# A change to a kernel

A Trainium2 kernel in Tile for eight cores. Each change is traced through the code before it is run; then its result is given, and at the end why.

## The inputs

From the reference program:

~~~python
kernel_name = 'mk_xattn_seq_d1_seqx_r2_07db13'
_drawn_inputs = setup_float32
def setup_float32(seed: int=0):
    np.random.seed(seed)
    _w = jnp.asarray
    def _rec_inputs():
        import jax
        import jax.numpy as jnp
        _rk = jax.random.key(0)
        x = -7.109e-05 + 0.9999 * jax.random.normal(jax.random.fold_in(_rk, 1), (8, 224, 512), jnp.float32)
        _lenS = 224 - jax.random.randint(jax.random.fold_in(_rk, 7), (8,), 0, max(1, 224 // 4) + 1, jnp.int32)
        _lenS2 = 750 - jax.random.randint(jax.random.fold_in(_rk, 8), (8,), 0, max(1, 750 // 4) + 1, jnp.int32)
        _ctx_1024P = jax.random.normal(jax.random.fold_in(_rk, 11), (8, 16, 512), jnp.float32)
        _ctx_1024c = jax.random.dirichlet(jax.random.fold_in(_rk, 511), 0.3 * jnp.ones((16,), jnp.float32), (8, 750))
        _ctx_1024t = jnp.einsum('bsk,bkd->bsd', _ctx_1024c, _ctx_1024P)
        _ctx_1024t = _ctx_1024t * jax.lax.rsqrt(jnp.mean(jnp.square(_ctx_1024t)) + 1e-12) * 0.953939
        ctx_1024 = -5.72187e-05 + 0.999849 * (_ctx_1024t + 0.3 * jax.random.normal(jax.random.fold_in(_rk, 611), (8, 750, 512), jnp.float32))
        return (x, ctx_1024)
    x, ctx_1024 = _rec_inputs()
    def _L0_xattn_setup():
        import jax, jax.numpy as jnp
        import numpy as np
        TOPK = 10
        NUM_HEADS = 16
        key = jax.random.key(0)
        ks = jax.random.split(key, 8)
        B, N, S, D = (32, 1024, 1024, 512)
        sc = 1.0 / np.sqrt(D)
        return {'base_hidden': jax.random.normal(ks[0], (B, N, D), jnp.float32), 'scaffold_hidden': jax.random.normal(ks[1], (B, S, D), jnp.float32), 'in_proj_w': jax.random.normal(ks[2], (3 * D, D), jnp.float32) * sc, 'in_proj_b': jax.random.normal(ks[3], (3 * D,), jnp.float32) * 0.02, 'out_w': jax.random.normal(ks[4], (D, D), jnp.float32) * sc, 'out_b': jax.random.normal(ks[5], (D,), jnp.float32) * 0.02, 'score_w': jax.random.normal(ks[6], (1, D), jnp.float32) * sc, 'score_b': jax.random.normal(ks[7], (1,), jnp.float32) * 0.02}
    _L0_xattn_all = _L0_xattn_setup()
    _L0_xattn_in = {k: v for k, v in _L0_xattn_all.items() if k in ('in_proj_w', 'in_proj_b', 'out_w', 'out_b', 'score_w', 'score_b')}
    del _L0_xattn_all
    return {'x': x, 'ctx_1024': ctx_1024, 'L0_xattn_in_proj_w': _L0_xattn_in['in_proj_w'], 'L0_xattn_in_proj_b': _L0_xattn_in['in_proj_b'], 'L0_xattn_out_w': _L0_xattn_in['out_w'], 'L0_xattn_out_b': _L0_xattn_in['out_b'], 'L0_xattn_score_w': _L0_xattn_in['score_w'], 'L0_xattn_score_b': _L0_xattn_in['score_b']}
def setup_float32(seed=0):
    import zlib
    import numpy as np
    out = dict(_drawn_inputs(seed))
    spreads = {}
    factors = {'L0_xattn_in_proj_b': 8.0, 'L0_xattn_out_b': 8.0}
    for name, (base, spread) in spreads.items():
        noise = np.random.default_rng([zlib.crc32(name.encode()), seed]).standard_normal(out[name].shape)
        drawn = base * np.exp(spread * noise) if base else spread * noise
        out[name] = jnp.asarray(drawn.astype(out[name].dtype))
    for name, factor in factors.items():
        out[name] = (out[name] * factor).astype(out[name].dtype)
    return out
def setup_inputs():
    return {k: jnp.asarray(v).astype(jnp.bfloat16) for k, v in setup_float32(0).items()}
~~~

## The kernel

This version passes the check below.

~~~python
import numpy as np
import concourse.bass as bass
import concourse.tile as tile
from concourse import mybir
BF = mybir.dt.bfloat16
F32 = mybir.dt.float32
U32 = mybir.dt.uint32
I32 = mybir.dt.int32
ALU = mybir.AluOpType
ACTF = mybir.ActivationFunctionType
AX = mybir.AxisListType
ET = mybir.EngineType
B, N, D, S, H, DH, K = 8, 224, 512, 750, 16, 32, 10
NT = 112
NC, KC = 6, 125
LIMIT = 1e17
def input_shard_spec():
    eight = ("core_a", "core_b", "hbm")
    return {"ctx_1024": (eight, None, None), "L0_xattn_out_w": (("core_a", "core_b"), "hbm")}
def kernel(tc, ins, outs):
    nc = tc.nc
    x, ctx = ins["x"], ins["ctx_1024"]
    w_in, b_in = ins["L0_xattn_in_proj_w"], ins["L0_xattn_in_proj_b"]
    w_out, b_out = ins["L0_xattn_out_w"], ins["L0_xattn_out_b"]
    w_sc = ins["L0_xattn_score_w"]
    out = outs[0]
    outf = out[:, :, :].rearrange("b n d -> (b n) d")
    scale = float(1.0 / np.sqrt(np.float32(DH)))
    v, a, pe, gp, sp = nc.vector, nc.scalar, nc.tensor, nc.gpsimd, nc.sync
    vcopy, acopy = v.tensor_copy, a.copy
    with tc.sbuf_pool(name="sb", bufs=1) as sb, tc.psum_pool(name="ps", bufs=8) as pp, tc.manual_schedule(
        engines={ET.PE, ET.DVE, ET.Activation, ET.SP, ET.Pool}
    ):
        def bank(shape, dt=F32, name="bank"):
            return pp.tile(shape, dt, name=name, tag="bank")
        x_sb = sb.tile([NT, 2, D], BF, name="x_sb")
        wq_sb = sb.tile([128, 4, D], BF, name="wq_sb")
        wv_sb = sb.tile([128, 256], BF, name="wv_sb")
        wo_sb = sb.tile([128, 256], BF, name="wo_sb")
        wk_sb = sb.tile([128, 4, D], BF, name="wk_sb")
        c_sb = sb.tile([KC, NC, D], BF, name="c_sb")
        ws_row = sb.tile([128, D], BF, name="ws_row")
        b12 = sb.tile([128, 128], BF, name="b12")
        bo_row = sb.tile([128, D], BF, name="bo_row")
        zt = sb.tile([128, 512], BF, name="zt")
        ident = sb.tile([128, 128], BF, name="ident")
        v.memset(b12[:], 0.0)
        v.memset(zt[:], 0.0)
        v.memset(ident[:], 0.0)
        gp.memset(ws_row[:], 0.0)
        onehot = sb.tile([NT, 2, 128], BF, name="onehot")
        gp.memset(onehot[:], 0.0)
        gp.dma_start(out=wo_sb[:], in_=w_out[:, :])
        gp.dma_start(out=b12[0:12, :], in_=b_in[:].rearrange("(o d) -> o d", o=12))
        v.memset(bo_row[:], 0.0)
        pid = sp.partition_id()
        c_d = ctx[0, :, :].rearrange("(k p) d -> p k d", p=KC)
        wk_d = w_in[D : 2 * D, :].rearrange("(c p) d -> p c d", p=128)
        x_d = x[bass.ds(pid, 1), :, :].rearrange("b (t p) d -> p (b t) d", p=NT)
        a.dma_start(out=c_sb[:, 0:2, :], in_=c_d[:, 0:2, :])
        a.dma_start(out=ws_row[0:1, :], in_=w_sc[:, :])
        for t in range(2):
            sp.dma_start(out=x_sb[:, t, :], in_=x_d[:, t, :])
        wq_d = w_in[0:D, :].rearrange("(c p) d -> p c d", p=128)
        for i in range(2):
            sp.dma_start(out=wq_sb[:, 2 * i : 2 * i + 2, :], in_=wq_d[:, 2 * i : 2 * i + 2, :])
        sp.dma_start(out=wv_sb[:], in_=w_in[bass.ds((pid // 2) * 128 + 2 * D, 128), bass.ds((pid % 2) * 256, 256)])
        sp.dma_start(out=c_sb[:, 2:3, :], in_=c_d[:, 2:3, :])
        sp.dma_start(out=c_sb[:, 3:5, :], in_=c_d[:, 3:5, :])
        sp.dma_start(out=wk_sb[:, 0:2, :], in_=wk_d[:, 0:2, :])
        sp.dma_start(out=c_sb[:, 5:6, :], in_=c_d[:, 5:6, :])
        sp.dma_start(out=wk_sb[:, 2:4, :], in_=wk_d[:, 2:4, :])
        xf = x[:, :, :].rearrange("b n d -> (b n) d")
        ones = sb.tile([1, 128], BF, name="ones")
        v.memset(ones[:], 1.0)
        onesb = sb.tile([128, 128], BF, name="onesb")
        v.memset(onesb[:], 1.0)
        oT = [sb.tile([128, 2, 128], BF, name=f"oT{h}") for h in range(2)]
        for h in range(2):
            v.memset(oT[h][:], 0.0)
        thr = sb.tile([NT, 2, N], F32, name="thr")
        v.memset(thr[:], -1e-37)
        seg = sb.tile([80, 7], F32, name="seg")
        v.memset(seg[:], float(N))
        hm = sb.tile([128, 4, K], F32, name="hm")
        v.memset(hm[:], 0.0)
        for j in range(4):
            v.memset(hm[32 * j : 32 * j + 32, j, :], scale)
        sel = sb.tile([128, 12, 40], BF, name="sel")
        v.memset(sel[:], 0.0)
        junk0 = sb.tile([1, 1], BF, name="junk0")
        a.activation(junk0[:], ones[:, 0:1], ACTF.Exp)
        gp.affine_select(out=ident[:], in_=ident[:], compare_op=ALU.not_equal, fill=1.0, base=0,
                         pattern=[[-1, 128]], channel_multiplier=1)
        identf = sb.tile([NT, NT], F32, name="identf")
        vcopy(identf[:], ident[:NT, :NT])
        for t in range(2):
            gp.affine_select(out=thr[:, t, :], in_=thr[:, t, :], compare_op=ALU.is_gt, fill=0.0, base=t * NT,
                             pattern=[[-1, N]], channel_multiplier=1)
        iota10 = sb.tile([NT, K], F32, name="iota10")
        gp.iota(iota10[:], pattern=[[1, K]], base=0, channel_multiplier=0, allow_small_or_imprecise_dtypes=True)
        rowid = sb.tile([NT, 2], BF, name="rowid")
        gp.iota(rowid[:], pattern=[[NT, 2]], base=0, channel_multiplier=1, allow_small_or_imprecise_dtypes=True)
        gp.affine_select(out=sel[:], in_=sel[:], compare_op=ALU.not_equal, fill=1.0, base=0,
                         pattern=[[-1, 12], [0, 40]], channel_multiplier=1)
        gp.affine_select(out=seg[:], in_=seg[:], compare_op=ALU.is_ge, fill=0.0, base=0,
                         pattern=[[-10, 7]], channel_multiplier=1)
        gp.dma_start(out=bo_row[0:1, :], in_=b_out[:].rearrange("(o d) -> o d", o=1))
        boff = sb.tile([80, 1], F32, name="boff")
        idx_b = sb.tile([80, 1], BF, name="idx_b")
        idx_i = sb.tile([70, 1], U32, name="idx_i")
        gate = sb.tile([1, 8], BF, name="gate")
        gate2 = sb.tile([1, 8], BF, name="gate2")
        def dummy(n, width=512):
            wt = bank([128, 512], name="warm")
            for _ in range(n):
                pe.matmul(wt[:, :width], lhsT=zt[:, 0:128], rhs=zt[:, :width], start=True, stop=True)
        def t_group(src, k, r):
            ps = bank([128, 4, 128], BF, name="tps")
            for c in range(4):
                pe.transpose(ps[:, c, :r], src[:r, k, c * 128 : (c + 1) * 128], ident[:r, :r])
            return ps
        cT = sb.tile([128, 4, S + 3], BF, name="cT")
        v.memset(cT[:, :, S : S + 3], 0.0)
        def c_group(k, eng):
            ps = t_group(c_sb, k, KC)
            eng(cT[:, :, k * KC : (k + 1) * KC], ps[:, :, :KC])
        wvo = sb.tile([128, 2, 2, 128], BF, name="wvo")
        wqT = sb.tile([128, 4, D], BF, name="wqT")
        w2T = sb.tile([128, 8, 2, 2, 128], BF, name="w2T")
        idx_mine = sb.tile([K, 1], F32, name="idx_mine")
        idx_all = sb.tile([80, 1], F32, name="idx_all")
        rows_all = sb.tile([80, D], BF, name="rows_all")
        mine = sb.tile([K, D], BF, name="mine")
        with tc.collective(replica_groups=[list(range(8))],
                           shared_outs=[idx_all[:], rows_all[:], w2T[:]], sems=3) as cc:
            dummy(5)
            dummy(1, 256)
            wps = bank([NT, D], name="wps")
            pe.matmul(wps[:], lhsT=onesb[:, :NT], rhs=ws_row[:], start=True, stop=True)
            c_group(0, acopy)
            c_group(1, acopy)
            dummy(1, 128)
            sval = sb.tile([NT, 2], F32, name="sval")
            rank = sb.tile([NT, 2, 2], F32, name="rank")
            less = sb.tile([NT, 2, K], F32, name="less")
            for t in range(2):
                junk = sb.tile([NT, D], F32, name=f"junka{t}")
                v.scalar_tensor_tensor(out=junk[:], in0=x_sb[:, t, :], scalar=1.0, in1=wps[:], op0=ALU.mult,
                                       op1=ALU.mult, accum_out=sval[:, t : t + 1])
            def wq_group(g, eng):
                ps = t_group(wq_sb, g, 128)
                eng(wqT[:, :, g * 128 : (g + 1) * 128], ps[:])
            for half in range(2):
                srow = bank([NT, NT], name="srow")
                pe.transpose(srow[:], sval[:, half : half + 1].to_broadcast([NT, NT]), identf[:])
                for t in range(2):
                    junk = sb.tile([NT, NT], F32, name=f"junkb{half}{t}")
                    v.scalar_tensor_tensor(out=junk[:], in0=srow[:], scalar=sval[:, t : t + 1],
                                           in1=thr[:, t, half * NT : (half + 1) * NT],
                                           op0=ALU.subtract, op1=ALU.is_gt, accum_out=rank[:, half, t : t + 1])
                if half == 0:
                    gp.tensor_tensor(out=less[:], in0=iota10[:].unsqueeze(1).to_broadcast([NT, 2, K]),
                                     in1=rank[:, 0, :].unsqueeze(2).to_broadcast([NT, 2, K]), op=ALU.subtract)
                    wq_group(0, acopy)
            wq_group(1, acopy)
            wq_group(2, acopy)
            v.tensor_tensor(out=onehot[:, :, :K], in0=less[:],
                            in1=rank[:, 1, :].unsqueeze(2).to_broadcast([NT, 2, K]), op=ALU.is_equal)
            wq_group(3, vcopy)
            pv = bank([128, 2, 2, 128], BF, name="pv")
            for i, src in enumerate((wv_sb, wo_sb)):
                for c in range(2):
                    pe.transpose(pv[:, i, c, :], src[:, c * 128 : (c + 1) * 128], ident[:])
            c_group(2, acopy)
            qps = [bank([128, 2, K], name="qps") for _ in range(2)]
            for h in range(2):
                pe.matmul(qps[h][:], lhsT=b12[:], rhs=sel[:, 2 * h : 2 * h + 2, :K], start=True, stop=False)
            xs_ps = bank([128, 4, K], name="xs_ps")
            for c in range(4):
                for t in range(2):
                    pe.matmul(xs_ps[:, c, :], lhsT=x_sb[:, t, c * 128 : (c + 1) * 128], rhs=onehot[:, t, :K],
                              start=(t == 0), stop=(t == 1))
            xsT = sb.tile([128, 4, K], BF, name="xsT")
            vcopy(xsT[:], xs_ps[:])
            ips = bank([K, 1], name="ips")
            for t in range(2):
                pe.matmul(ips[:], lhsT=onehot[:, t, :K], rhs=rowid[:, t : t + 1], start=(t == 0), stop=(t == 1))
            vcopy(idx_mine[:], ips[:])
            vcopy(wvo[:], pv[:])
            c_group(3, acopy)
            qbd = sb.tile([128, 4, 4, K], BF, name="qbd")
            for h in range(2):
                for gg in range(2):
                    g = 2 * h + gg
                    for c in range(4):
                        pe.matmul(qps[h][:, gg, :], lhsT=wqT[:, c, g * 128 : (g + 1) * 128], rhs=xsT[:, c, :],
                                  start=False, stop=(gg == 1 and c == 3))
                v.tensor_tensor(out=qbd[:, 2 * h : 2 * h + 2, :, :],
                                in0=qps[h][:].unsqueeze(2).to_broadcast([128, 2, 4, K]),
                                in1=hm[:].unsqueeze(1).to_broadcast([128, 2, 4, K]), op=ALU.mult)
            qk = sb.tile([128, 4, 160], BF, name="qk")
            tp4 = t_group(c_sb, 4, KC)
            def keyed(h):
                for i in range(2):
                    kps = bank([128, 2, 80], name="kps")
                    for c in (2 * i, 2 * i + 1):
                        for gg in range(2):
                            g = 2 * h + gg
                            pe.matmul(kps[:, c % 2, gg * 40 : gg * 40 + 40], lhsT=wk_sb[:, g, c * 128 : (c + 1) * 128],
                                      rhs=qbd[:, g, :, :], start=True, stop=True)
                    (vcopy if i == 0 else acopy)(qk[:, 2 * i : 2 * i + 2, h * 80 : h * 80 + 80], kps[:])
            keyed(0)
            acopy(cT[:, :, 4 * KC : 5 * KC], tp4[:, :, :KC])
            i0 = cc.remote_dma_broadcast_einops(idx_all[:], idx_mine[:], remote_sem=cc.sems[0],
                                                repeat="R q f -> S (R q) f")
            i1 = cc.remote_dma_broadcast_einops(w2T[:], wvo[:], remote_sem=cc.sems[1],
                                                repeat="R p i c f -> S p R i c f")
            gp.memset(gate[:], 0.0)
            sp.dma_start(out=gate2[:], in_=gate[:])
            sp.dma_start(out=outf[N:, :], in_=xf[N:, :], cond=(pid == 0))
            def seen(*tiles):
                for t in tiles:
                    sp.value_load(t.bitcast(I32))
            seen(wk_sb[0:1, 0, 0:2], c_sb[0:1, 5, 0:2], wk_sb[0:1, 2, 0:2], wo_sb[0:1, 0:2], b12[0:1, 0:2],
                 bo_row[0:1, 0:2], gate2[0:1, 0:2])
            c_group(5, vcopy)
            def open_project(fps, i):
                pe.matmul(fps[i][:].rearrange("p a b -> p (a b)"), lhsT=onesb[:],
                          rhs=bo_row[:, i * 256 : (i + 1) * 256], start=True, stop=False)
            fps = [bank([128, 2, 128], name="fps") for _ in range(2)]
            for i in range(2):
                open_project(fps, i)
            nots = sb.tile([NT, 2], F32, name="nots")
            xm = sb.tile([NT, 2, D], BF, name="xm")
            own = [sb.tile([NT, D], BF, name=f"own{t}") for t in range(2)]
            ohT = sb.tile([K, 2, NT], BF, name="ohT")
            gp.tensor_tensor(out=nots[:], in0=rank[:, 0, :], in1=rank[:, 1, :], op=ALU.add)
            gp.tensor_scalar(out=nots[:], in0=nots[:], scalar1=float(K), scalar2=None, op0=ALU.is_ge)
            for t in range(2):
                gp.tensor_scalar(out=xm[:, t, :], in0=x_sb[:, t, :], scalar1=nots[:, t : t + 1], scalar2=None,
                                 op0=ALU.mult)
            def logits(h, between={}):
                t = bank([128, NC, 80], name="Lt")
                for k in range(NC):
                    if k in between:
                        between[k]()
                    for c in range(4):
                        pe.matmul(t[:, k, :], lhsT=cT[:, c, k * KC : k * KC + 128],
                                  rhs=qk[:, c, h * 80 : (h + 1) * 80], start=(k == 0 and c == 0),
                                  stop=(k == NC - 1 and c == 3))
                return t
            pT = sb.tile([KC, NC, 160], BF, name="pT")
            uT = sb.tile([128, 4, 160], BF, name="uT")
            rB = sb.tile([128, 160], F32, name="rB")
            halves = [slice(0, 80), slice(80, 160)]
            def pairs(h):
                p2 = sb.tile([KC, NC // 2, 80], BF, name=f"p2{h}")
                v.tensor_tensor(out=p2[:], in0=pT[:, 0 : NC // 2, halves[h]], in1=pT[:, NC // 2 :, halves[h]], op=ALU.add)
                return p2
            def sums(s, src):
                dps = bank([128, s.stop - s.start], name="dps")
                n = len(src)
                for k in range(n):
                    pe.matmul(dps[:], lhsT=onesb[:KC, :], rhs=src[k], start=(k == 0), stop=(k == n - 1))
                v.reciprocal(rB[:, s], dps[:])
                return dps
            def attend(s, i, between=None):
                n = s.stop - s.start
                ups = bank([128, 2, n], name="ups")
                for c in (2 * i, 2 * i + 1):
                    for k in range(NC):
                        if between is not None and (c, k) == (2 * i, 2):
                            between()
                        pe.matmul(ups[:, c % 2, :], lhsT=c_sb[:, k, c * 128 : (c + 1) * 128], rhs=pT[:, k, s],
                                  start=(k == 0), stop=(k == NC - 1))
                def divide():
                    v.tensor_tensor(out=uT[:, 2 * i : 2 * i + 2, s], in0=ups[:],
                                    in1=rB[:, s].unsqueeze(1).to_broadcast([128, 2, n]), op=ALU.mult)
                return divide
            def open_heads(ops, h, gs):
                pe.matmul(ops[:, gs].rearrange("p g j q -> p g (j q)"), lhsT=b12[:],
                          rhs=sel[:, 8 + 2 * h + gs.start : 8 + 2 * h + gs.stop, :], start=True, stop=False)
            def heads(ops, h, todo, last):
                for gg, c in todo:
                    g = 2 * h + gg
                    pe.matmul(ops[:, gg, :, :], lhsT=w2T[:, 2 * g + c // 2, 0, c % 2, :],
                              rhs=uT[:, c, g * 40 : (g + 1) * 40], start=False, stop=((gg, c) == last))
            def diagonal(ops, h, gs, engines):
                done = []
                for j in range(4):
                    q = slice(32 * j, 32 * j + 32)
                    on = engines[j % len(engines)]
                    copy = on(oT[h][q, gs, :K], ops[q, gs, j, :])
                    for other, where in done:
                        if where is not on:
                            tc.declare_no_dep(copy.ins, other.ins, reason="other partitions")
                    done.append((copy, on))
            def project(fps, todo):
                for i, h, gg in todo:
                    pe.matmul(fps[i][:], lhsT=oT[h][:, gg, :],
                              rhs=w2T[:, bass.ds(4 * i + h, 2, step=2), 1, gg, :],
                              start=False, stop=(h == 1 and gg == 1))
            def rows(fps):
                for i in range(2):
                    acopy(mine[:, i * 256 : (i + 1) * 256], fps[i][:K].rearrange("p a b -> p (a b)"))
                psA = bank([128, 128], name="ownA")
                pe.matmul(psA[:], lhsT=ident[:NT, :], rhs=xm[:, 1, :128], start=True, stop=False)
                pe.matmul(own_ps[:], lhsT=ident[:NT, :], rhs=xm[:, 1, 128:], start=True, stop=False)
                for i in range(2):
                    part = slice(i * 256, (i + 1) * 256)
                    ps = bank([NT, 256], name="ownp")
                    pe.matmul(ps[:], lhsT=ohT[:, 0, :], rhs=mine[:, part], start=True, stop=True)
                    v.tensor_tensor(out=own[0][:, part], in0=ps[:], in1=xm[:, 0, part], op=ALU.add)
                    if i == 0:
                        pe.matmul(psA[:NT, :], lhsT=ohT[:, 1, :], rhs=mine[:, :128], start=False, stop=True)
                        pe.matmul(own_ps[:NT, :128], lhsT=ohT[:, 1, :], rhs=mine[:, 128:256], start=False,
                                  stop=False)
                    else:
                        pe.matmul(own_ps[:NT, 128:], lhsT=ohT[:, 1, :], rhs=mine[:, part], start=False, stop=True)
                vcopy(own[1][:, :128], psA[:NT, :])
                store.append(sp.dma_start(out=outf[0:NT, :], in_=own[0][:]))
            own_ps = bank([128, D - 128], name="ownB")
            store = []
            ext = sb.tile([1, 160], F32, name="ext")
            esum = sb.tile([1, 2], F32, name="esum")
            flag = sb.tile([1, 1], I32, name="flag")
            Lt = logits(0, {4: lambda: keyed(1)})
            a.activation(pT[:, :, 0:80], Lt[:KC], ACTF.Exp)
            Lt = logits(1)
            a.activation(pT[:, :, 80:160], Lt[:KC], ACTF.Exp)
            cc.wait_inc(cc.sems[0], i0, acquire=[idx_all[:]])
            cc.wait_inc(cc.sems[1], i1, acquire=[w2T[:]])
            seen(idx_all[0:1, :], w2T[0:1, 0, 0, 0, 0:2])
            v.tensor_reduce(out=boff[:], in_=seg[:], axis=AX.X, op=ALU.add)
            vcopy(idx_b[:], idx_all[:])
            p2 = [pairs(0), None]
            def extremes(h):
                v.scalar_tensor_tensor(out=ext[:, halves[h]], in0=den[h][0:1, :], scalar=1.0,
                                       in1=rB[0:1, halves[h]], op0=ALU.mult, op1=ALU.max, accum_out=esum[:, h : h + 1])
            den = [None, None]
            den[0] = sums(halves[0], [p2[0][:, k, :] for k in range(3)])
            p2[1] = pairs(1)
            attend(halves[0], 0)()
            d01 = attend(halves[0], 1)
            d01()
            def sums1():
                den[1] = sums(halves[1], [p2[1][:, k, :] for k in range(3)])
            d10 = attend(halves[1], 0, sums1)
            extremes(0)
            d10()
            ops0 = bank([128, 2, 4, K], name="ops")
            open_heads(ops0, 0, slice(0, 1))
            heads(ops0, 0, [(0, c) for c in range(4)], (0, 3))
            diagonal(ops0, 0, slice(0, 1), [acopy])
            late = attend(halves[1], 1)
            ohp = bank([128, 2, NT], BF, name="ohp")
            for t in range(2):
                pe.transpose(ohp[:, t, :], onehot[:, t, :], ident[:NT, :NT])
            open_heads(ops0, 0, slice(1, 2))
            heads(ops0, 0, [(1, c) for c in range(4)], (1, 3))
            diagonal(ops0, 0, slice(1, 2), [acopy])
            late()
            extremes(1)
            gp.tensor_scalar(out=flag[:], in0=esum[:, 0:1], scalar1=esum[:, 1:2], scalar2=LIMIT, op0=ALU.add,
                             op1=ALU.is_lt)
            ops1 = bank([128, 2, 4, K], name="ops")
            open_heads(ops1, 1, slice(0, 2))
            heads(ops1, 1, [(gg, c) for gg in range(2) for c in range(2)], None)
            project(fps, [(0, 0, 0)])
            heads(ops1, 1, [(gg, c) for gg in range(2) for c in (2, 3)], (1, 3))
            diagonal(ops1, 1, slice(0, 2), [vcopy, acopy])
            acopy(ohT[:], ohp[:K])
            project(fps, [(1, 0, 0), (0, 0, 1), (1, 0, 1)])
            shift = bank([70, 1], name="shift")
            pe.matmul(shift[:], lhsT=ident[:80, K:80], rhs=idx_b[:], start=True, stop=True)
            v.tensor_tensor(out=idx_i[:], in0=shift[:], in1=boff[:70, :], op=ALU.add)
            project(fps, [(0, 1, 0), (0, 1, 1), (1, 1, 0), (1, 1, 1)])
            rows(fps)
            safe = nc.values_load(flag[0:1, 0:1], min_val=0, max_val=1,
                                  skip_runtime_bounds_check_because="a comparison's result")
            with tc.If(safe == 0):
                mk = sb.tile([KC, 2, 160], F32, name="mk")
                mx = sb.tile([KC, 160], BF, name="mx")
                nmB = sb.tile([KC, 160], F32, name="nmB")
                Ls = sb.tile([KC, NC, 160], F32, name="Ls")
                Lts = []
                for b in range(2):
                    Lt = bank([128, 3, 160], name="Lt")
                    for k in range(3):
                        for c in range(4):
                            pe.matmul(Lt[:, k, :], lhsT=cT[:, c, (3 * b + k) * KC : (3 * b + k) * KC + 128],
                                      rhs=qk[:, c, :], start=(k == 0 and c == 0), stop=(k == 2 and c == 3))
                    v.tensor_reduce(out=mk[:, b, :], in_=Lt[:KC].rearrange("p k r -> p r k"), axis=AX.X, op=ALU.max)
                    Lts.append(Lt)
                v.tensor_tensor(out=mx[:], in0=mk[:, 0, :], in1=mk[:, 1, :], op=ALU.max)
                mB = bank([KC, 160], name="mB")
                for h, s in enumerate(halves):
                    nmx = sb.tile([80, 1], F32, name=f"nmx{h}")
                    dg = sb.tile([80, 80], BF, name=f"dg{h}")
                    mps = bank([80, KC], BF, name="mps")
                    pe.transpose(mps[:], mx[:, s], ident[:KC, :KC])
                    v.tensor_reduce(out=nmx[:], in_=mps[:], axis=AX.X, op=ALU.max, negate=True)
                    v.tensor_scalar(out=dg[:], in0=ident[:80, :80], scalar1=nmx[:], scalar2=None, op0=ALU.mult)
                    pe.matmul(mB[:, s], lhsT=onesb[:80, :KC], rhs=dg[:], start=True, stop=True)
                vcopy(nmB[:], mB[:])
                for b in range(2):
                    ks = slice(3 * b, 3 * b + 3)
                    v.tensor_tensor(out=Ls[:, ks, :], in0=Lts[b][:KC],
                                    in1=nmB[:].unsqueeze(1).to_broadcast([KC, 3, 160]), op=ALU.add)
                    a.activation(pT[:, ks, :], Ls[:, ks, :], ACTF.Exp)
                both = slice(0, 160)
                sums(both, [pT[:, k, :] for k in range(NC)])
                attend(both, 0)()
                attend(both, 1)()
                for h in range(2):
                    ops = bank([128, 2, 4, K], name="ops")
                    open_heads(ops, h, slice(0, 2))
                    heads(ops, h, [(gg, c) for gg in range(2) for c in range(4)], (1, 3))
                    diagonal(ops, h, slice(0, 2), [vcopy, acopy])
                fps = [bank([128, 2, 128], name="fps") for _ in range(2)]
                for i in range(2):
                    open_project(fps, i)
                project(fps, [(i, h, gg) for h in range(2) for gg in range(2) for i in range(2)])
                rows(fps)
            i3 = cc.remote_dma_broadcast_einops(rows_all[:], mine[:], remote_sem=cc.sems[2],
                                                repeat="R q f -> S (R q) f")
            cc.wait_inc(cc.sems[2], i3, acquire=[rows_all[:]])
            seen(rows_all[0:1, 0:2])
        scatter = gp.indirect_dma_start(out=outf, out_offset=bass.IndirectOffsetOnAxis(ap=idx_i[:, :1], axis=0),
                              in_=rows_all[K:80, :], in_offset=None)
        acopy(own[1][:, 128:], own_ps[:NT])
        store.append(a.dma_start(out=outf[NT:N, :], in_=own[1][:]))
        for t in range(3):
            tc.declare_no_dep(*((scatter.ins, store[t].ins) if t < 2 else (store[t].ins, scatter.ins)),
                              reason="the scattered rows belong to batches 1 to 7, the stored to batch 0")
~~~

## The check

Each version is built for the chip and then run in the instruction-level simulator with its race detector on. The run must end, and the outputs must be finite and agree with the reference within bounds. A version can fail by a data race, a semaphore race, a deadlock, NaN or inf, wrong values, a read of memory that it has not written, or a refusal by the build. The simulator fills memory that was never written with NaN and refuses most reads of bytes that still belong to an earlier tile. Tile gives a tile its slot at its first write; tiles of one tag take their slots in the order in which the code first writes them, while other ready work may be reordered; a deadlock over slots is found when the kernel is built. The race detector takes semaphore waits and drains, with what follows from them, as order. Queue order serves between TensorE's matmuls and transposes, except in the row-tile case below; on another engine it does not order a compute instruction's write after an earlier compute instruction's read, whatever the distance. It also counts as data races, when nothing orders them, two engines on one PSUM bank and 32-partition quadrant, reads included; two matmuls from different row tiles of one tiling mode into one bank and quadrant; and two Pool instructions in which different Q7 cores both read or both write the same 16 partitions, the cores being counted from each operand's start partition. A wait on an engine's compute instruction covers its earlier compute instructions. Most reads of SBUF or PSUM bytes last written under another tensor's name are refused, padding included.

## Change 1, to the kernel above

~~~diff
--- before.py
+++ after.py
@@ -264,19 +264,28 @@
                 for k in range(n):
                     pe.matmul(dps[:], lhsT=onesb[:KC, :], rhs=src[k], start=(k == 0), stop=(k == n - 1))
                 v.reciprocal(rB[:, s], dps[:])
-                return dps
-            def attend(s, i, between=None):
+            def column(h):
+                for k in range(NC // 2):
+                    pe.matmul(den[h][:80, 80:81], lhsT=p2[h][:, k, :], rhs=onesb[:KC, 0:1], start=(k == 0),
+                              stop=(k == NC // 2 - 1))
+            def invert(h):
+                v.reciprocal(rc[h][:], den[h][:80, 80:81])
+                v.tensor_scalar(out=dg2[h][:], in0=ident[:80, :80], scalar1=rc[h][:], scalar2=None, op0=ALU.mult)
+            def spread(h):
+                pe.matmul(den[h][:, :80], lhsT=onesb[:80, :], rhs=dg2[h][:], start=True, stop=True)
+                acopy(rB[:, halves[h]], den[h][:, :80])
+            def attend(s, i, by, between={}):
                 n = s.stop - s.start
                 ups = bank([128, 2, n], name="ups")
                 for c in (2 * i, 2 * i + 1):
                     for k in range(NC):
-                        if between is not None and (c, k) == (2 * i, 2):
-                            between()
+                        if (c - 2 * i, k) in between:
+                            between[c - 2 * i, k]()
                         pe.matmul(ups[:, c % 2, :], lhsT=c_sb[:, k, c * 128 : (c + 1) * 128], rhs=pT[:, k, s],
                                   start=(k == 0), stop=(k == NC - 1))
                 def divide():
                     v.tensor_tensor(out=uT[:, 2 * i : 2 * i + 2, s], in0=ups[:],
-                                    in1=rB[:, s].unsqueeze(1).to_broadcast([128, 2, n]), op=ALU.mult)
+                                    in1=by.unsqueeze(1).to_broadcast([128, 2, n]), op=ALU.mult)
                 return divide
             def open_heads(ops, h, gs):
                 pe.matmul(ops[:, gs].rearrange("p g j q -> p g (j q)"), lhsT=b12[:],
@@ -322,8 +331,9 @@
                 store.append(sp.dma_start(out=outf[0:NT, :], in_=own[0][:]))
             own_ps = bank([128, D - 128], name="ownB")
             store = []
-            ext = sb.tile([1, 160], F32, name="ext")
-            esum = sb.tile([1, 2], F32, name="esum")
+            ext = [sb.tile([80, 1], BF, name=f"ext{h}") for h in range(2)]
+            rc = [sb.tile([80, 1], F32, name=f"rc{h}") for h in range(2)]
+            dg2 = [sb.tile([80, 80], BF, name=f"dgr{h}") for h in range(2)]
             flag = sb.tile([1, 1], I32, name="flag")
             Lt = logits(0, {4: lambda: keyed(1)})
             a.activation(pT[:, :, 0:80], Lt[:KC], ACTF.Exp)
@@ -336,40 +346,39 @@
             vcopy(idx_b[:], idx_all[:])
             p2 = [pairs(0), None]
             def extremes(h):
-                v.scalar_tensor_tensor(out=ext[:, halves[h]], in0=den[h][0:1, :], scalar=1.0,
-                                       in1=rB[0:1, halves[h]], op0=ALU.mult, op1=ALU.max, accum_out=esum[:, h : h + 1])
-            den = [None, None]
-            den[0] = sums(halves[0], [p2[0][:, k, :] for k in range(3)])
+                v.tensor_tensor(out=ext[h][:], in0=den[h][:80, 80:81], in1=rc[h][:], op=ALU.max)
+            den = [bank([128, 82], name="den") for _ in range(2)]
+            by = [rB[:, halves[h]] for h in range(2)]
+            column(0)
+            invert(0)
             p2[1] = pairs(1)
-            attend(halves[0], 0)()
-            d01 = attend(halves[0], 1)
+            d00 = attend(halves[0], 0, by[0])
+            d01 = attend(halves[0], 1, by[0], {(0, 1): lambda: spread(0)})
+            d00()
+            d10 = attend(halves[1], 0, by[1], {(0, 0): lambda: (column(1), invert(1)), (1, 4): lambda: spread(1)})
             d01()
-            def sums1():
-                den[1] = sums(halves[1], [p2[1][:, k, :] for k in range(3)])
-            d10 = attend(halves[1], 0, sums1)
             extremes(0)
             d10()
+            late = attend(halves[1], 1, by[1])
             ops0 = bank([128, 2, 4, K], name="ops")
-            open_heads(ops0, 0, slice(0, 1))
-            heads(ops0, 0, [(0, c) for c in range(4)], (0, 3))
-            diagonal(ops0, 0, slice(0, 1), [acopy])
-            late = attend(halves[1], 1)
+            for gg in range(2):
+                open_heads(ops0, 0, slice(gg, gg + 1))
+                heads(ops0, 0, [(gg, c) for c in range(4)], (gg, 3))
+                diagonal(ops0, 0, slice(gg, gg + 1), [acopy])
             ohp = bank([128, 2, NT], BF, name="ohp")
             for t in range(2):
                 pe.transpose(ohp[:, t, :], onehot[:, t, :], ident[:NT, :NT])
-            open_heads(ops0, 0, slice(1, 2))
-            heads(ops0, 0, [(1, c) for c in range(4)], (1, 3))
-            diagonal(ops0, 0, slice(1, 2), [acopy])
             late()
             extremes(1)
-            gp.tensor_scalar(out=flag[:], in0=esum[:, 0:1], scalar1=esum[:, 1:2], scalar2=LIMIT, op0=ALU.add,
-                             op1=ALU.is_lt)
             ops1 = bank([128, 2, 4, K], name="ops")
             open_heads(ops1, 1, slice(0, 2))
             heads(ops1, 1, [(gg, c) for gg in range(2) for c in range(2)], None)
             project(fps, [(0, 0, 0)])
+            for h in range(2):
+                pe.matmul(den[0][0:1, 81:82], lhsT=ext[h][:], rhs=onesb[:80, 0:1], start=(h == 0), stop=(h == 1))
             heads(ops1, 1, [(gg, c) for gg in range(2) for c in (2, 3)], (1, 3))
             diagonal(ops1, 1, slice(0, 2), [vcopy, acopy])
+            v.tensor_scalar(out=flag[:], in0=den[0][0:1, 81:82], scalar1=LIMIT, scalar2=None, op0=ALU.is_lt)
             acopy(ohT[:], ohp[:K])
             project(fps, [(1, 0, 0), (0, 0, 1), (1, 0, 1)])
             shift = bank([70, 1], name="shift")
@@ -411,8 +420,8 @@
                     a.activation(pT[:, ks, :], Ls[:, ks, :], ACTF.Exp)
                 both = slice(0, 160)
                 sums(both, [pT[:, k, :] for k in range(NC)])
-                attend(both, 0)()
-                attend(both, 1)()
+                attend(both, 0, rB[:])()
+                attend(both, 1, rB[:])()
                 for h in range(2):
                     ops = bank([128, 2, 4, K], name="ops")
                     open_heads(ops, h, slice(0, 2))
~~~

### Trace

1. The diff, in order.
 - `sums` loses its `return dps`. `column`, `invert` and `spread` are new; they work on `den[h]`, `rc[h]`, `dg2[h]`, `rB` and `p2[h]`.
 - `attend` gains the operand `by`, and its `between` becomes a dictionary.
 - `ext` becomes two [80,1] BF tiles, `esum` goes, and `rc` (F32) and `dg2` (BF [80,80]) arrive.
 - `den` becomes two [128,82] F32 tiles of tag "bank". The calls around `attend`, `open_heads` and `diagonal` are reordered.
 - The flag moves from Pool to two matmuls into `den[0][0:1, 81:82]` plus a DVE compare.
 - The calls in the `If` pass `rB[:]`.

2. Shapes of the new matmuls.
 - `column`: lhsT `p2[h][:, k, :]` is [125,80], rhs `onesb[:KC, 0:1]` is [125,1], output [80,1]. k runs 0, 1, 2, with start at 0 and stop at 2 (`NC // 2 - 1`). `pairs` gives three slabs, so all 750 keys are summed.
 - `spread`: lhsT `onesb[:80, :]` is [80,128], rhs `dg2[h]` is [80,80], output [128,80]. Column q sums a diagonal matrix, giving rc[q] on all 128 partitions, the layout that `rB[:, halves[h]]` needs.
 - Flag: lhsT `ext[h]` [80,1], rhs [80,1], output [1,1].
 All six operands are bf16 in SBUF starting at partition 0, and every output stays in one 2 KiB bank (82 columns are 328 bytes). Shapes close.

3. Legality of the new vector work. `invert` reads one PSUM input and writes F32 SBUF; its `tensor_scalar` takes `ident[:80, :80]` with an F32 [80,1] pointer scalar. `extremes` takes `den[h][:80, 80:81]` from PSUM and `rc[h]` from SBUF, so only one tensor comes from PSUM, which is the limit in the Trainium skill's PSUM page. The flag compare reads PSUM on DVE into an I32 SBUF cell; Pool could not have read it, and the code does move it to `v`. All legal.

4. Do the start flags in the shared `den` bank destroy anything? In `den[0]` the order on PE is column (col 80), spread (cols 0 to 79, start=True), then the flag pair (col 81, start on h=0). The skill's PSUM page says that a start clears bits over the bank and written quadrants, never data. Column's three matmuls are consecutive with no start between them in that bank, so col 80 is a full sum before spread. `extremes(0)` reads col 80 afterwards, as data only. The flag pair has nothing between h=0 and h=1, so the second adds onto the first. No sum is cut.

5. Written before read? Col 80 rows 0 to 79 come from `column`; `acopy(rB[:, halves[h]], den[h][:, :80])` reads exactly spread's [128,80]; the flag reads row 0 of col 81. `p2[1]` is assigned before the `column(1)` lambda runs. `ext[h]` and `dg2[h]` are wholly written before PE reads them. Nothing unwritten is read.

6. Two engines on one bank: ACT reads `den[0][:, :80]` and DVE `extremes(0)` reads col 80. Can they overlap? `extremes(0)` follows `d00()` and `d01()` on DVE, and these read `rB` cols 0 to 79, which that ACT copy wrote; the wait on ACT's completion precedes them. For h=1, `extremes(1)` follows `late()`, which needs the second ACT copy. PE spread against `invert`'s read: spread needs `dg2[h]`, made after the reciprocal on DVE. The flag matmul in `den[0]` needs `ext[1]`, written after `extremes(0)` on the same engine, and a wait on a DVE instruction covers its earlier ones. The compare then waits for the matmuls. Every pair is ordered by data.

7. Slots, eight. Before this stretch the long holders are `fps` (2); `own_ps` is first written only in `rows`. Both `Lt` tiles end at their Exps, and the `kps` tiles at their copies. First writes in order: den0 (3 live), ups00 (4), ups01 (5), den1 (6), ups10 (7), ups11 (8). `den[1]` is requested before ups00, but the slot comes at first write, so that order is harmless.
 - ops0 needs a slot: ups00 ends at `d00()`, which needs spread(0), a matmul inside the ups01 loop and so earlier on PE.
 - ohp takes ups01's slot, ended by `d01()`.
 - ops1 takes ups10's, ended by `d10()`, which needs spread(1) at (1,4) of the ups10 loop, again earlier.
 - shift comes after `late()`, which frees ups11.
 - `rows` needs psA, own_ps and two ownp. By then ops0, ohp, ops1, shift, den0 and den1 have their last readers issued ahead, depending on no later PE instruction.
 No slot cycle.

8. Cross-engine cycles. DVE order: invert(0), pairs(1), `d00`, invert(1), `d01`, extremes(0), `d10`, late, extremes(1), vcopy diagonals, flag.
 - `d00` waits for spread(0), which waits for invert(0), earlier on DVE.
 - invert(1) waits for column(1), which waits for pairs(1) on DVE and sits on PE after ups01, whose matmuls need nothing from `d00`.
 - `d10` waits for spread(1), which needs invert(1).
 - The flag pair on PE waits for extremes(1), which needs ups11, issued earlier on PE. The DVE diagonals need the later `heads(ops1)`, after the flag pair; the compare follows them.
 - ACT takes spread(0), spread(1), then the ops0 diagonals, in an order consistent with PE.
 No cycle.

9. `ops0` now has both halves back to back after `late`. The second `open_heads` has start=True in the bank while ACT may still read half 0: does anything order it? `diagonal` suppresses only edges between its own copies, and with `[acopy]` the test `where is not on` is never true. The copy-to-matmul edge on one bank stays, which is Tile's bank tracking within one tensor. Half 0's data is also copied before its bits are cleared. Closed.

10. Removed Pool flag: did a later Pool access lean on it? `scatter` reads `idx_i` (DVE) and `rows_all` (acquired by `cc.wait_inc`), each with its own producer. `values_load(flag…)` now reads a DVE result, tracked as a tile. No wait is orphaned.

11. Numbers. `dg2` rounds the reciprocal to bf16, a relative error of at most about 2^-9, and `uT` is rounded to bf16 straight after. `ext` is bf16 too, but it only meets LIMIT 1e17; with logits of order one, denominators are near 10^3 and 160 of them sum near 10^5, so the flag is 1. Each new value, max(den, 1/den) summed, is what `accum_out` gathered before. Off the diagonal, 0 × rc stays 0 since rc is finite.

12. The `If` block. `sums(both, …)` no longer returns, and its result was unused there. `by=rB[:]` broadcasts to [128,2,160], and the default `between={}` matches no key. `dg{h}` and `dgr{h}` are different names.

13. Weighing: no fault survived. The riskiest new access is `extremes(h)` reading `den[h]` beside ACT's copy from the same bank; the earlier `d00()`/`late()` reads of `rB` close it. The residual risk lies in the extra bf16 rounding and in an unseen builder limit. The forecast is a pass.

Verdict before the run: it passes the check (chance of passing: 88 in 100).

### Result

The version passed the check.

## Why change 1 passed

A near version read memory that it had not written, or went out of bounds:

~~~text
concourse.bass_interp.WorkerFailure: Worker process crashed during simulation: 1 (exit code 1), 2 (exit code 1), 3 (exit code 1), 4 (exit code 1), 5 (exit code 1), 6 (exit code 1), 7 (exit code 1), 8 (exit code 1)
Worker 1 raised RuntimeError: Attempt to read data for sbuf tensor dgr1_382 (id: 68) accessed memory that's uninitialized
(The other workers' errors are in this exception's `raised`, and on stderr.)
~~~

From that version to this one:

~~~diff
--- before.py
+++ after.py
@@ -356,6 +356,5 @@
             d01 = attend(halves[0], 1, by[0], {(0, 1): lambda: spread(0)})
             d00()
-            d10 = attend(halves[1], 0, by[1], {(0, 0): lambda: column(1), (1, 4): lambda: spread(1)})
-            invert(1)
+            d10 = attend(halves[1], 0, by[1], {(0, 0): lambda: (column(1), invert(1)), (1, 4): lambda: spread(1)})
             d01()
             extremes(0)
~~~

The riskiest point is where `dg2[1]` is written relative to the matmul that reads it. `spread(1)` reads it through `rhs=dg2[h][:]`, and its lambda runs inside `attend(halves[1], 0, by[1], ...)`, before that call returns. The line that keeps it right is `(0, 0): lambda: (column(1), invert(1))`: at c offset 0, k 0 it emits the column sum, the reciprocal and the `dg2[1]` write. `(1, 4): lambda: spread(1)` comes later in the same loops, so the write precedes the read in the code and a dependency can be recorded.

The near version kept `column(1)` at (0, 0) but put `invert(1)` after the `attend` call. `spread(1)` was then traced with no earlier writer of `dg2[1]`, and the simulator reported a read of uninitialized `dgr1_382`, the name given by `name=f"dgr{h}"`. The rule comes from the message together with the dependency tracking: a wait is made for a write already traced, and a later one cannot serve an earlier read.

The shared `den` bank also holds. The PSUM page says `first_mm` clears bits and not data, so column 80 survives `spread` and the flag matmuls. The reads of `rB` in `d00()` and `late()` put ACT's copy ahead of `extremes`.

On a chip. No chip run of this version is shown, and a pass in the simulator leaves that open.

The trace in hindsight. The forecast was right. Step 5 decided it with "`dg2[h]` are wholly written before PE reads them", though it quoted no line for `dg2[1]`; step 8 gives the right vector order, with invert(1) between `d00` and `d01`. Step 13 ranked the `den` bank as the riskiest access and passed over this order.

Step 11 is false in "a relative error of at most about 2^-9": bf16 has 8 significant bits, so rounding errs by up to about 2^-8. Its "logits of order one" was an estimate. Step 6 is loose in "The flag matmul in `den[0]` needs `ext[1]`": the first of the pair reads only `ext[0]`, which `extremes(0)` itself writes from that bank, so the order holds all the same. The pass settles that the extra rounding stays within the check's bounds, and that the build found no slot deadlock and no refusal.

To carry over. When work is interleaved through callbacks inside a loop that emits instructions, list the emission order of each new tile's write and read; a writer placed after the enclosing call comes too late for a reader emitted inside it.
